# A change to a kernel

A Trainium2 kernel in raw Bass. Each change is traced through the code before it is run; then its result is given, and at the end why.

## The inputs

From the reference program:

~~~python
kernel_name = 'mk_seq_postln_d1_jaxref_r4_95e708'
~~~

The reference program's inputs, by name, type and shape:

~~~text
L0_attn_x: float32 [8, 512, 256]
L0_attn_Wq: float32 [256, 256]
L0_attn_bq: float32 [256]
L0_attn_Wk: float32 [256, 256]
L0_attn_bk: float32 [256]
L0_attn_Wv: float32 [256, 256]
L0_attn_bv: float32 [256]
L0_attn_Wo: float32 [256, 256]
L0_attn_bo: float32 [256]
L0_attn_head_mask: float32 [16]
L0_ffn_wq: float32 [256, 256]
L0_ffn_wk: float32 [256, 256]
L0_ffn_wv: float32 [256, 256]
L0_ffn_wo: float32 [256, 256]
L0_ffn_w_router: float32 [256, 8]
L0_ffn_wg: float32 [8, 256, 704]
L0_ffn_wu: float32 [8, 256, 704]
L0_ffn_wd: float32 [8, 704, 256]
L0_ffn_g1: float32 [256]
L0_ffn_g2: float32 [256]
~~~

## The kernel

This version passes the check below. Parts that the changes do not touch are left out, as marked.

~~~python
from contextlib import ExitStack, contextmanager
import numpy as np
import concourse.bass as bass
from concourse import mybir
ALU = mybir.AluOpType
ACT = mybir.ActivationFunctionType
AX = mybir.AxisListType
F32 = mybir.dt.float32
F16 = mybir.dt.float16
BF16 = mybir.dt.bfloat16
I32 = mybir.dt.int32
ds = bass.ds
P = 128
B, S, D = 8, 512, 256
H, DH = 16, 16
T = B * S
QT = S // P
NT = T // P
KD = D // P
G, HG = 4, 4
E, F = 8, 704
FT = (F + P - 1) // P
FR = F - (FT - 1) * P
SLOT = 256
MT = 2 * T // SLOT + E - 1
SPARE = MT * SLOT
HI = SPARE // P
WP = E * D * F // P // B
LN_EPS, RMS_EPS = 1e-5, 1e-6
NEG = -1.0e30
class Tensors:
    pass
@contextmanager
def stage_semaphores(nc, prefix):
    handles = []
    def sem(name):
        handles.append(nc.alloc_semaphore(name=prefix + name))
        return handles[-1]
    yield sem
    nc.clear_and_free_semaphores(handles)
    nc.all_engine_barrier()
def setup(nc, t, w_in, router_in, first_in, row_in, vec_in):
    with ExitStack() as ctx:
        sem = ctx.enter_context(stage_semaphores(nc, ""))
        w32 = ctx.enter_context(nc.sbuf_tensor("w32", [P, 8, KD, D], F32))
        r32 = ctx.enter_context(nc.sbuf_tensor("r32", [P, KD, E], F32))
        scale = ctx.enter_context(nc.sbuf_tensor("w_scale", [P, 8, KD], F32))
        bv_wide = ctx.enter_context(nc.sbuf_tensor("bv_wide", [P, 2, KD, P], F16))
        ps_bias = ctx.enter_context(nc.psum_tensor("ps_bias", [P, D], F32))
        loaded, filled, scaled, split_hi, split_lo = map(sem, (
            "setup_loaded", "setup_filled", "weight_scale_ready", "weights_hi", "weights_lo"))
        w_loaded = [sem(f"weight_loaded{j}") for j in range(9)]
        others_loaded, bias_mm = sem("others_loaded"), sem("bias_mm")
        bv_hi, bv_lo, bias_out = sem("bv_hi"), sem("bv_lo"), sem("bias_out")
        block = ctx.enter_context(nc.Block())
        mask_loaded, mask_scaled = sem("mask_loaded"), sem("mask_scaled")
        def by_dim(x, o):
            return x[:, o * P // 2:(o + 1) * P // 2].rearrange("p (d i) -> p d i", i=4)
        def by_head(x, o):
            return x.rearrange("p (i o d) -> p o d i", o=2, d=DH)[:, o]
        @block.sync
        def _(sync):
            for dst, src in first_in:
                sync.dma_start(dst, src, allow_slow_non_contiguous=True).then_inc(loaded, 16)
            for j, w in enumerate(w_in):
                if j == 3:
                    for dst, src in row_in:
                        sync.dma_start(dst, src, allow_slow_non_contiguous=True).then_inc(mask_loaded, 16)
                sync.dma_start(w32[:, j], w.rearrange("(k p) n -> p k n", p=P)).then_inc(w_loaded[j], 16)
            sync.dma_start(r32[:], router_in.rearrange("(k p) n -> p k n", p=P)).then_inc(w_loaded[8], 16)
            for dst, src in vec_in:
                sync.dma_start(dst, src, allow_slow_non_contiguous=True).then_inc(others_loaded, 16)
            sync.wait_ge(others_loaded, 16 * len(vec_in))
            sync.wait_ge(bias_out, 3)
        @block.gpsimd
        def _(pool):
            pool.memset(t.ident32[:], 0.0).then_inc(filled, 1)
            pool.memset(t.mask_qk[:], 0.0).then_inc(filled, 1)
            pool.memset(t.mask_kq[:], 0.0).then_inc(filled, 1)
            pool.wait_ge(filled, 3)
# ... lines 81 to 93 stand in the diff
            pe.wait_ge(split_lo, 8)
            pe.wait_ge(bv_hi, KD)
            pe.wait_ge(bv_lo, KD)
            n = 0
            for wh, bh in ((0, 0), (1, 0), (0, 1)):
                for k in range(KD):
                    mm = pe.matmul(ps_bias[:], bv_wide[:, bh, k], t.w_proj[:, 3, wh, k], start=n == 0, stop=n == 5)
                    n += 1
            mm.then_inc(bias_mm, 1)
        @block.vector
        def _(vector):
            vector.memset(scale[:], 1.0).then_inc(scaled, 1)
            vector.wait_ge(scaled, 1)
            vector.memset(scale[:, 0], DH ** -0.5).then_inc(scaled, 1)
            vector.wait_ge(loaded, 16 * len(first_in))
            vector.tensor_scalar(scale[:, 4], t.g1[:], DH ** -0.5, None, ALU.mult).then_inc(scaled, 1)
            for j in (5, 6):
                vector.tensor_copy(scale[:, j], t.g1[:]).then_inc(scaled, 1)
            vector.tensor_scalar(t.bq[:], t.bq[:], DH ** -0.5, None, ALU.mult).then_inc(scaled, 1)
            vector.wait_ge(scaled, 6)
            vector.wait_ge(mask_loaded, 16 * len(row_in))
            vector.tensor_copy(scale[:, 3], t.head_mask[:]).then_inc(mask_scaled, 1)
            for k in range(KD):
                wide = t.bv[:, k:k + 1].broadcast_to([P, P])
                vector.tensor_copy(bv_wide[:, 0, k], wide).then_inc(bv_hi, 1)
                vector.wait_ge(bv_hi, k + 1)
                vector.tensor_tensor(bv_wide[:, 1, k], wide, bv_wide[:, 0, k], ALU.subtract).then_inc(bv_lo, 1)
            vector.wait_ge(mask_scaled, 1)
            for j in range(8):
                for k in range(KD):
                    n = j * KD + k + 1
                    vector.wait_ge(split_hi, n)
                    if j in (0, 1, 4, 5):
                        for c, o in ((0, 0), (0, 1), (1, 0), (1, 1)):
                            part = slice(c * P, (c + 1) * P)
                            low = vector.scalar_tensor_tensor(
                                by_dim(t.w_proj[:, j, 1, k, part], o), by_head(w32[:, j, k, part], o),
                                scale[:, j, k:k + 1], by_dim(t.w_proj[:, j, 0, k, part], o), ALU.mult, ALU.subtract)
                        low.then_inc(split_lo, 1)
                    else:
                        vector.scalar_tensor_tensor(t.w_proj[:, j, 1, k], w32[:, j, k], scale[:, j, k:k + 1],
                                                    t.w_proj[:, j, 0, k], ALU.mult, ALU.subtract).then_inc(split_lo, 1)
            for k in range(KD):
                vector.wait_ge(split_hi, 8 * KD + k + 1)
                vector.tensor_tensor(t.w_router[:, 1, k], r32[:, k], t.w_router[:, 0, k],
                                     ALU.subtract).then_inc(split_lo, 1)
            vector.wait_ge(split_lo, 9 * KD)
            vector.wait_ge(bias_mm, 1)
            vector.wait_ge(others_loaded, 16 * len(vec_in))
            vector.tensor_tensor(t.bo[:], ps_bias[:], t.bo[:], ALU.add).then_inc(bias_out, 1)
            for first in (0, P // 2):
                low_dims = slice(first, first + P // 4)
                vector.tensor_scalar(t.sin[low_dims], t.sin[low_dims], -1.0, None, ALU.mult).then_inc(bias_out, 1)
        @block.scalar
        def _(act):
            act.wait_ge(scaled, 6)
            for j in range(8):
                act.wait_ge(w_loaded[j], 16)
                if j == 3:
                    act.wait_ge(mask_scaled, 1)
                for k in range(KD):
                    if j in (0, 1, 4, 5):
                        for c, o in ((0, 0), (0, 1), (1, 0), (1, 1)):
                            part = slice(c * P, (c + 1) * P)
                            high = act.activation(by_dim(t.w_proj[:, j, 0, k, part], o),
                                                  by_head(w32[:, j, k, part], o), ACT.Copy, scale=scale[:, j, k:k + 1])
                        high.then_inc(split_hi, 1)
                    else:
                        act.activation(t.w_proj[:, j, 0, k], w32[:, j, k], ACT.Copy,
                                       scale=scale[:, j, k:k + 1]).then_inc(split_hi, 1)
            act.wait_ge(w_loaded[8], 16)
            for k in range(KD):
                act.activation(t.w_router[:, 0, k], r32[:, k], ACT.Copy).then_inc(split_hi, 1)
            act.wait_ge(split_hi, 9 * KD)
def attention_tensors(nc, ctx, t):
    sb = lambda n, s, d: ctx.enter_context(nc.sbuf_tensor(n, s, d))
    t.ident_bf = sb("ident_bf", [P, P], BF16)
    t.mask_qk, t.mask_kq = sb("mask_qk", [P, HG, P], BF16), sb("mask_kq", [P, HG, P], BF16)
    t.cos, t.sin = sb("rope_cos", [P, S], F32), sb("rope_sin", [P, S], F32)
    t.w_proj = sb("w_proj", [P, 8, 2, KD, D], F16)
# ... lines 174 to 177 left out
def attention_layers(nc, t, xT_dram, x_dram, x1_dram, matrices):
# ... lines 179 to 187 left out
    at = lambda u, kt: 0 if kt % 2 == 0 else width(u, kt - 1)
# ... lines 189 to 214 left out
    with ExitStack() as ctx:
# ... lines 216 to 218 left out
        ps = lambda n, s, d: ctx.enter_context(nc.psum_tensor("a_" + n, s, d))
# ... lines 220 to 231 left out
        probs = sb("probs", [P, 2, HG, 2 * S], F32)
# ... lines 233 to 249 left out
        ps_s, ps_m = ps("ps_s", [P, 3, S], F32), ps("ps_m", [P, 3, S], F32)
# ... lines 251 to 254 left out
        swapped, cos_out, sin_out, rope_out, qk_hi, qk_lo = map(sem, (
            "swapped", "cos_out", "sin_out", "rope_out", "qk_hi", "qk_lo"))
# ... lines 257 to 266 left out
        part_stored, squared, x_summed, n_out, filled, power_set = map(sem, (
            "part_stored", "squared", "x_summed", "n_out", "filled", "power_set"))
# ... lines 269 to 272 left out
        def score_items(u, quarter):
            if not causal(u):
                return [("whole", 2 * (quarter % 2) + i % 2, 2 * (quarter // 2) + i // 2) for i in range(4)]
            return ((("first", 0, 0), ("first", 1, 0), ("diagonal", 1, 0), ("first", 2, 0)),
                    (("first", 3, 0), ("second", 0, 1), ("diagonal", 0, 0), ("second", 1, 1)),
# ... lines 278 to 281 left out
        def _(sync):
# ... lines 283 to 294 left out
            def swap(h):
                if half(h) and causal(h // 2):
# ... lines 297 to 301 left out
                    for d, s in ((0, m), (m, 0), (2 * m, 3 * m), (3 * m, 2 * m)):
                        sync.dma_start(q_swap[d:d + m], q32[s:s + m, h % 2]).then_inc(swapped, 16)
# ... lines 304 to 308 left out
            def load_qk(h):
                if not half(h):
                    return
                if h == 0:
                    sync.wait_ge(filled, 1)
# ... lines 314 to 316 left out
                for o in range(2):
                    src = qk_dram[h].rearrange("f (o d i) s -> o d f (i s)", o=2, i=4)[o]
                    for n, (q_part, k_part) in enumerate(((0, 3), (0, 2), (1, 2))):
                        first = o * P // 2 + n * DH
                        sync.dma_start(qkx[first:first + DH, :, h % 4].rearrange("p w i s -> p w (i s)"),
                                       src[:, q_part:k_part + 1:k_part - q_part]).then_inc(qk_loaded[h % 4], 16)
            def load_rows(h):
                if half(h):
                    emptied_piece(sync, "rows", h // 2, h % 2)
                    for o in range(2):
                        first = o * P // 2 + 3 * DH
                        sync.dma_start(qkx[first:first + 1, 0, h % 4], rows[4 * o:4 * o + 4, h % 2]
# ... lines 329 to 426 left out
        def _(pool):
# ... lines 428 to 435 left out
            def turn_half(h):
                if half(h) and causal(h // 2):
                    k = h - NH // 2
                    pool.wait_ge(swapped, 64 * (k + 1))
# ... lines 440 to 522 left out
            for i, value in enumerate((-0.5, LN_EPS, RMS_EPS, -1.0)):
# ... lines 524 to 551 left out
        def _(pe):
# ... lines 553 to 582 left out
            def turn_x(u, hl):
                pe.wait_ge(x_loaded, 16 * (u + 1))
                for k in range(KD):
                    for q in range(QT):
                        first = hl * D + k * P
                        mm = pe.transpose(ps_x16[:, k * S + q * P:k * S + (q + 1) * P],
                                          x_parts[:, q, first:first + P], t.ident16[:])
# ... lines 590 to 631 left out
                if piece is None:
                    return
                kind, u, k = piece
                if numbers[piece] > 0:
                    pe.wait_ge(piece_out, numbers[piece])
                if kind == "qk":
                    project(u, k)
                elif kind == "v":
                    project_v(u, k)
                elif kind == "turn":
                    turn_x(u, k)
                elif kind == "rows":
                    turn_maxima(u, k)
                elif kind == "out":
                    project_out(u, k)
                elif kind == "parts":
                    turn_parts(u, k)
                else:
                    route(u)
            def where(n, j):
                o, i = j % 2, 2 * (n % 2) + j // 2
                first = o * P // 2
                return first, (n // 2) % 4, i
            def free_score(n, number):
                h = n // 2
                if number == items(n):
                    pe.wait_ge(rows_loaded[h % 4], 32 * (h // 4 + 1))
                if number >= 3:
                    pe.wait_ge(exp_out, number - 2)
            def free_maximum(n, number):
                h = n // 2
                if number == items(n):
                    pe.wait_ge(qk_loaded[h % 4], 96 * (h // 4 + 1))
                if number >= 3:
                    pe.wait_ge(max_out, number - 2)
            def product(out, n, j, kt, q0, start=True, stop=True, q1=S):
                first, r, pair = where(n, j)
                return pe.matmul(out, kx[first:first + 49, r, pair, kt * P:(kt + 1) * P],
                                 qx[first:first + 49, r, pair, q0:q1], start=start, stop=stop)
            def dot(out, n, j, q, k0, k1, start=True, stop=True):
                first, r, pair = where(n, j)
                return pe.matmul(out, qx[first:first + 48, r, pair, q * P:(q + 1) * P],
                                 kx[first:first + 48, r, pair, k0:k1], start=start, stop=stop)
            def score(n, quarter, i):
                u = n // G
                if not group(n) or i >= len(score_items(u, quarter)):
                    return
                kind, j, k = score_items(u, quarter)[i]
                if kind == "diagonal":
                    return
                number = items(n) + scores_before(u, quarter) + i
                bank = number % 3
                free_score(n, number)
                if kind == "whole":
                    mm = product(ps_s[:, bank], n, j, k, 0)
                elif kind == "first":
                    mm = product(ps_s[:, bank, 0:3 * P], n, j, 0, P)
                else:
                    w = S - (k + 1) * P
                    for a in range(2):
                        mm = product(ps_s[:, bank, a * w:(a + 1) * w], n, 2 * a + j, k, (k + 1) * P)
                mm.then_inc(scores_mm, 1)
            def maximum(n, quarter, i):
                if group(n) and plain(n // G):
                    number = items(n) + 4 * quarter + i
                    free_maximum(n, number)
                    dot(ps_m[:, number % 3], n, (1, 0, 3, 2)[i], quarter, 0, S).then_inc(max_mm, 1)
            def causal_maximum(n, quarter, i):
                if not (group(n) and causal(n // G)):
                    return
                number = items(n) + 3 * quarter + i
                free_maximum(n, number)
                bank, o = number % 3, (1, 0, 0, 1)[quarter]
                if i == 0:
                    q = 2 - quarter // 2
                    for a in range(2):
                        mm = dot(ps_m[:, bank, a * q * P:(a + 1) * q * P], n, 2 * a + o, q, 0, q * P)
                else:
                    mm = dot(ps_m[:, bank, 0:3 * P], n, 2 * (quarter // 2) + o, 3, 0, 3 * P)
                mm.then_inc(max_mm, 1)
# ... lines 712 to 730 stand in the diff
                        kt = 2 * k + a // 2
                        scored = product(ps_s[:, s_bank, part], n, 2 * (a % 2) + o, kt, kt * P,
                                         start=False, stop=a == 3, q1=(kt + 1) * P)
                    if maximum_here:
                        q, j = 2 * (quarter // 2) + a // 2, 2 * (a % 2) + m_half
                        found = dot(ps_m[:, m_bank, part], ahead, j, q, q * P, (q + 1) * P, start=False, stop=a == 3)
                if score_here:
                    scored.then_inc(scores_mm, 1)
                if maximum_here:
                    found.then_inc(max_mm, 1)
            def weigh(n, kt):
                if not group(n):
                    return
                u, g = n // G, n % G
                pe.wait_ge(exp_out, items(n) + 8 if kt < 2 else items(n + 1))
                if kt == 0:
                    emptied_piece(pe, "v", u, 1)
                    if n > 0:
                        pe.wait_ge(o_out, n)
                w, first = width(u, kt), at(u, kt)
                for j in range(HG):
                    mm = pe.matmul(ps_o[32 * j:32 * (j + 1), S - w:S], v_one[:, u % 2, kt, g * HG + j, :],
                                   probs[:, kt // 2, j, first:first + w], start=kt == 0, stop=kt == QT - 1)
                mm.then_inc(pv_mm, 1)
            for n in range(FIRST, LAST):
                for quarter in range(4):
                    for i in range(2):
                        score(n, quarter, i)
                        maximum(n + 3, quarter, i)
                        if i == 0:
                            causal_maximum(n + 3, quarter, 0)
                    a_piece(n, quarter)
                    diagonals(n, n + 3, quarter)
                    for i in range(2, 4):
                        score(n, quarter, i)
                        maximum(n + 3, quarter, i)
                        if i == 3:
                            causal_maximum(n + 3, quarter, 2)
                    if quarter < 2:
                        weigh(n - 1, 2 + quarter)
                    else:
                        weigh(n, quarter - 2)
        @block.scalar
        def _(act):
            def move_qk(u, c):
                h, w = 2 * u + c // 2, c % 2
                filled_piece(act, "qk", u, c)
                if h >= 2:
                    act.wait_ge(qk_lo, h - 1)
                if causal(u):
                    act.activation(q32[:, h % 2, w], ps_x[:], ACT.Copy).then_inc(piece_out, 1)
                else:
                    bias = (t.bk if w else t.bq)[:, c // 2:c // 2 + 1]
                    act.activation(q32[:, h % 2, w], ps_x[:], ACT.Identity, bias=bias).then_inc(piece_out, 1)
            def move_v(u, i):
                filled_piece(act, "v", u, i)
                if u >= 2:
                    act.wait_ge(pv_mm, 16 * (u - 1))
                else:
                    act.wait_ge(filled, 2)
                act.activation(v_one[:, u % 2, 2 * i:2 * i + 2, :, 0:DH],
                               ps_x[:].rearrange("p (k h d) -> p k h d", k=2, d=DH), ACT.Copy).then_inc(piece_out, 1)
            def move_rows(u, c):
                h = 2 * u + c
                filled_piece(act, "rows", u, c)
                if h >= 2:
                    act.wait_ge(rows_loaded[(h - 2) % 4], 32 * ((h - 2) // 4 + 1))
                act.activation(rows[:, h % 2], ps_x16[0:8, 0:S], ACT.Copy).then_inc(piece_out, 1)
            def move_x(u):
                filled_piece(act, "turn", u, 0)
                filled_piece(act, "v", u - 2, 1)
                act.activation(xT[:, u % 2, 0].rearrange("p k s -> p (k s)"), ps_x16[:], ACT.Copy).then_inc(piece_out, 1)
            def move_parts(u):
                filled_piece(act, "parts", u, 0)
                if causal(u - 1):
                    filled_piece(act, "logits", u - 1, 0)
                act.activation(nT[:, 0].rearrange("p k s -> p (k s)"), ps_x16[:], ACT.Copy).then_inc(piece_out, 1)
            def empty_piece(n, i):
                piece = piece_at(n, i)
                if piece is None:
# ... lines 811 to 822 left out
            def exponential(n, quarter, i):
# ... lines 824 to 834 left out
                src = ps_s[:, number % 3]
                if kind == "whole":
                    dst = probs[:, k // 2, j, (k % 2) * S:(k % 2 + 1) * S]
                elif kind == "first":
                    src, dst = src[:, 0:3 * P], probs[:, 0, j, P:S]
                elif kind == "diagonal":
                    gap = at(u, 2 * k + 1)
                    dst = probs[:, k, j:HG:2, 0:2 * gap].rearrange("p j (k q) -> p k j q", k=2)[:, :, :, 0:P]
                    src = src.rearrange("p (k j q) -> p k j q", k=2, j=2)
                else:
                    w, first = S - (k + 1) * P, at(u, k) + P
                    src = src[:, 0:2 * w].rearrange("p (j q) -> p j q", j=2)
                    dst = probs[:, k // 2, j:HG:2, first:first + w]
# ... lines 848 to 906 left out
        def _(vector):
# ... lines 908 to 913 left out
            def row_max(n, quarter, i):
                if group(n) and plain(n // G):
# ... lines 916 to 920 left out
                    take(n, number, shift_max[:, (n // 2) % 2, quarter, j % 2, pair:pair + 1], ps_m[:, number % 3])
            def causal_row_max(n, quarter, i):
# ... lines 923 to 927 left out
                if i == 0:
                    q = 2 - quarter // 2
                    take(n, number, neg_off[:, s, q, o, pair:pair + 2],
                         ps_m[:, bank, 0:2 * q * P].rearrange("p (j k) -> p j k", j=2))
                elif i == 1:
                    q = 2 * (quarter // 2)
                    take(n, number, neg_max[:, s, q:q + 2, 1 - o, pair:pair + 2],
                         ps_m[:, bank].rearrange("p (q j k) -> p q j k", q=2, j=2))
                else:
                    pair += quarter // 2
                    take(n, number, neg_off[:, s, 3, o, pair:pair + 1], ps_m[:, bank, 0:3 * P])
# ... lines 939 to 1025 left out
            vector.memset(kx, 1.0).then_inc(filled, 1)
            vector.memset(v_one[:], 1.0).then_inc(filled, 1)
            vector.memset(neg_off[:], -NEG).then_inc(filled, 1)
            vector.wait_ge(filled, 3)
# ... lines 1030 to 1075 left out
def load_experts(sync, t, experts):
    for e in experts:
# ... lines 1078 to 1085 left out
        for hl in range(2):
            down = t.w_dram[2][hl][e]
            sync.dma_start(t.w_down[:, e, hl, 0:FT - 1],
                           down[0:(FT - 1) * P].rearrange("(k p) n -> p k n", p=P)).then_inc(t.down_loaded, 16)
            sync.dma_start(t.w_down[0:FR, e, hl, FT - 1], down[(FT - 1) * P:F]).then_inc(t.down_loaded, 16)
def route_tokens(nc, t):
    with ExitStack() as ctx:
        sem = ctx.enter_context(stage_semaphores(nc, "r_"))
        sb = lambda n, s, d: ctx.enter_context(nc.sbuf_tensor("r_" + n, s, d))
        ps = lambda n, s, d: ctx.enter_context(nc.psum_tensor("r_" + n, s, d))
# ... lines 1096 to 1101 left out
        both = sb("both", [P, NT, E], F32)
        gap, e_gap, one_more = sb("gap", [P, NT], F32), sb("e_gap", [P, NT], F32), sb("one_more", [P, NT], F32)
        earlier, ones = sb("earlier", [P, P], F32), sb("ones", [P, P], F32)
# ... lines 1105 to 1109 left out
        before, row = sb("before", [P, E, NT], F32), sb("row", [P, NT, E], F32)
# ... lines 1111 to 1136 left out
        def _(pool):
            iota = lambda out, pattern, base, mult: pool.iota(
                out, pattern, base=base, channel_multiplier=mult,
# ... lines 1140 to 1150 left out
            pool.affine_select(out=earlier[:], in_=ones[:], pattern=[[1, P]], compare_op=ALU.is_gt, fill=0.0,
                               base=0, channel_multiplier=-1).then_inc(made, 1)
# ... lines 1153 to 1168 left out
        def _(pe):
# ... lines 1170 to 1176 left out
            for v, values in enumerate((by_tile, by_row)):
# ... lines 1178 to 1186 left out
        def _(vector):
# ... lines 1188 to 1196 left out
            for c in range(2):
# ... lines 1198 to 1202 left out
                if c == 0:
                    chained(vector.scalar_tensor_tensor(flat(left[:]), flat(chosen[:, 0]), NEG, flat(source[:]),
# ... lines 1205 to 1225 left out
            chained(vector.tensor_tensor(row[:], ps_c[:, 0].rearrange("p (k e) -> p k e", e=E),
                                         before[:].rearrange("p e k -> p k e"), ALU.add))
            for c in range(2):
                chained(vector.tensor_tensor(mine[:], row[:], chosen[:, c], ALU.mult))
# ... lines 1230 to 1254 left out
def expert_tiles(nc, t):
    with ExitStack() as ctx:
# ... lines 1257 to 1259 left out
        ps = lambda n, s, d: ctx.enter_context(nc.psum_tensor("e_" + n, s, d))
# ... lines 1261 to 1328 left out
        def _(pe):
# ... lines 1330 to 1355 left out
            def down(r, s):
# ... lines 1357 to 1373 left out
            def tile(r, s, before, following):
# ... lines 1375 to 1379 left out
                if before is not None:
                    down(*before)
# ... lines 1382 to 1393 left out
            down(LAST + 1, 0)
# ... lines 1395 to 1425 left out
        def _(vector):
# ... lines 1427 to 1430 left out
            def tile(r, s, before):
                for i in range(FG):
                    c = s * FG + i
                    bank, turns = c % 2, r * FG + c // 2
                    parts = [(P, slice(0, 2))] if i < FG - 1 else [(P, slice(0, 1)), (FR, slice(1, 2))]
# ... lines 1436 to 1442 left out
                    for rows, m in parts:
                        f = slice(2 * i + m.start, 2 * i + m.stop)
# ... lines 1445 to 1457 left out
def combine(nc, t, out):
    with ExitStack() as ctx:
# ... lines 1460 to 1469 left out
        first, summed, stat_out, aggregated, power, mid_out, rstd_out, shift_out, done = map(sem, (
            "first", "summed", "stat_out", "aggregated", "power", "mid_out", "rstd_out", "shift_out", "done"))
# ... lines 1472 to 1488 left out
        def _(pool):
            for i, value in enumerate((-0.5, LN_EPS, -1.0)):
# ... lines 1491 to 1504 left out
        def _(vector):
            def weigh(b, s, k):
                vector.wait_ge(loaded[s], k * 32 + 32)
                vector.wait_ge(done, before_last(b) * QT)
                for c, ready in enumerate((first, summed)):
                    for q in range(QT):
                        w = t.weight[:, :, ds(b * QT + q, 1)]
                        if c == 1:
                            vector.wait_ge(first, b * QT + (q + 1))
# ... lines 1514 to 1536 left out
def feed_forward_kernel(nc, a, out):
    with ExitStack() as top:
# ... lines 1539 to 1544 left out
        t.w_dram = [[dram(f"w_{name}_{hl}", [E, *shape], F16) for hl in ("hi", "lo")]
                    for name, shape in (("gate", (D, F)), ("up", (D, F)), ("down", (F, D)))]
# ... lines 1547 to 1550 left out
        with ExitStack() as ctx:
            attention_tensors(nc, ctx, t)
            row = lambda x: x.rearrange("(o n) -> o n", o=1).broadcast_to([P, x.shape[0]])
            head_columns = lambda dst, src: [
                (dst[o * P // 2:(o + 1) * P // 2], src.rearrange("(i o d) k -> o d i k", o=2, d=DH)[o]) for o in range(2)]
            setup(nc, t, [a["A_W" + k] for k in "qkvo"] + [a["F_w" + k] for k in "qkvo"], a["w_router"],
# ... lines 1557 to 1561 left out
                  [*head_columns(t.bk, a["bk"]), (t.g2[:, 0], row(a["g2"])), (t.bo[:], row(a["bo"])),
                   *[(x[first:first + P // 2], a[n][0:DH].rearrange("e (o s) -> e o s", o=1).broadcast_to([DH, 4, S]))
                     for x, n in ((t.cos, "cos"), (t.sin, "sin")) for first in (0, P // 2)]])
# ... lines 1565 to 1602 left out
~~~

## The check

Each version is built for the chip and then run in the instruction-level simulator with its race detector on. The run must end, and the outputs must be finite and agree with the reference within bounds. A version can fail by a data race, a semaphore race, a deadlock, NaN or inf, wrong values, a read of memory that it has not written, or a refusal by the build. The simulator fills memory that was never written with NaN and refuses most reads of bytes that still belong to an earlier tile.

## Change 1, to the kernel above

~~~diff
--- before.py
+++ after.py
@@ -81,13 +81,16 @@
             pool.affine_select(out=t.ident32[:], in_=t.ident32[:], pattern=[[-1, P]], compare_op=ALU.not_equal,
                                fill=1.0, base=0, channel_multiplier=1).then_inc(filled, 1)
             for i in range(HG):
-                for x, along, down in ((t.mask_qk, -1, 1), (t.mask_kq, 1, -1)):
-                    pool.affine_select(out=x[:, i], in_=x[:, i], pattern=[[along, P]], compare_op=ALU.is_ge,
-                                       fill=NEG, base=0, channel_multiplier=down).then_inc(filled, 1)
-            pool.wait_ge(filled, 12)
+                pool.affine_select(out=t.mask_kq[:, i], in_=t.mask_kq[:, i], pattern=[[1, P]], compare_op=ALU.is_ge,
+                                   fill=NEG, base=0, channel_multiplier=-1).then_inc(filled, 1)
+                for first, row in ((0, P // 2), (P // 2, 0)):
+                    x = t.mask_qk[first:first + P // 2, i]
+                    pool.affine_select(out=x, in_=x, pattern=[[-1, P]], compare_op=ALU.is_ge,
+                                       fill=NEG, base=row, channel_multiplier=1).then_inc(filled, 1)
+            pool.wait_ge(filled, 16)
             pool.tensor_copy(t.ident16[:], t.ident32[:]).then_inc(filled, 1)
             pool.tensor_copy(t.ident_bf[:], t.ident32[:]).then_inc(filled, 1)
-            pool.wait_ge(filled, 14)
+            pool.wait_ge(filled, 18)
         @block.tensor
         def _(pe):
             pe.wait_ge(split_hi, 8)
@@ -712,19 +715,24 @@
             def diagonals(n, ahead, quarter):
                 score_here = group(n) and causal(n // G)
                 maximum_here = group(ahead) and causal(ahead // G)
-                mask = lambda x: x.rearrange("p i q -> p (i q)")
+                halves = (slice(0, P // 2), slice(P // 2, P))
+                def masked(out, mask, swapped):
+                    for c in range(2):
+                        r = halves[c ^ swapped]
+                        pe.matmul(out[halves[c]], t.ident_bf[r, r], mask[r].rearrange("p i q -> p (i q)"),
+                                  start=True, stop=False)
                 if score_here:
                     i = 2 if quarter < 2 else 1
                     kind, o, k = score_items(n // G, quarter)[i]
                     number = items(n) + scores_before(n // G, quarter) + i
                     s_bank = number % 3
                     free_score(n, number)
-                    pe.matmul(ps_s[:, s_bank], t.ident_bf[:], mask(t.mask_kq[:]), start=True, stop=False)
+                    masked(ps_s[:, s_bank], t.mask_kq[:], 0)
                 if maximum_here:
                     number = items(ahead) + 3 * quarter + 1
                     m_bank, m_half = number % 3, (0, 1, 1, 0)[quarter]
                     free_maximum(ahead, number)
-                    pe.matmul(ps_m[:, m_bank], t.ident_bf[:], mask(t.mask_qk[:]), start=True, stop=False)
+                    masked(ps_m[:, m_bank], t.mask_qk[:], 1)
                 for a in range(4):
                     part = slice(a * P, (a + 1) * P)
                     if score_here:
~~~

### Trace

1. The hunks, in order.
- Setup, GpSimd: the `mask_qk` select becomes two half-partition selects with `base=row` for `(first, row)` in `((0, 64), (64, 0))`. The `mask_kq` select is unchanged. The waits on `filled` go 12→16 and 14→18.
- `diagonals`: new helper `masked(out, mask, swapped)` issues two matmuls, 64 contraction rows and 64 output partitions each, from `t.ident_bf[r, r]` and `mask[r]`, into `out[halves[c]]`.
- `masked(ps_s[:, s_bank], t.mask_kq[:], 0)` replaces one full matmul into a `ps_s` bank.
- `masked(ps_m[:, m_bank], t.mask_qk[:], 1)` replaces one full matmul into a `ps_m` bank.

2. Count of `filled` in setup. Three memsets give 3, the identity select gives 4. Each of the HG = 4 trips now adds 1 + 2 = 3, so 4 + 12 = 16, matching `pool.wait_ge(filled, 16)`. The two copies give 18, matching `wait_ge(filled, 18)`. The old count, 4 + 8 = 12, matches the old constant. Both waits ask for the full total issued so far, so no other mix of increments meets them.

3. Order on GpSimd. Each select reads what a memset wrote, and `pool.wait_ge(filled, 3)` stands between them. The selects touch disjoint bytes: a different `i`, tensor or partition half each time. Start partitions are 0 and 64, the operands are SBUF, and the two halves cover all 128 partitions for every `i`.

4. Contents of `mask_qk`. The old select keeps 0 where p − q ≥ 0 and fills NEG elsewhere. Does the channel index count from the slice's start or from partition 0? The Trainium skill does not say for this instruction. The pairs `(0, 64)` and `(64, 0)` fit a relative index.
- Relative: partitions 0..63 hold 64 + p − q, the old rows 64..127; partitions 64..127 hold p' − q, the old rows 0..63. The halves are swapped.
- Absolute: partitions 64..127 would hold old rows 64..127, and output rows 0..63 would get a wrong mask.
This stays open as a possible wrong-value fault, met only at the final comparison.

5. The product in `masked`. `t.ident_bf[r, r]` is a 64×64 identity block in either half, so `out[halves[c]]` receives `mask[r]` row for row.
- `swapped = 0`: c = 0 reads rows 0..63 into partitions 0..63; c = 1 reads rows 64..127 into 64..127.
- `swapped = 1`: c = 0 reads stored rows 64..127 (old rows 0..63 under the relative index) into partitions 0..63; c = 1 reads stored rows 0..63 into 64..127.
The bank then holds the old mask. The width is HG·P = 512 fp32, 2048 bytes, one bank. Both operands start on the same partition, 0 or 64.

6. Written-bits. Does the second `start=True` clear the first one's bits? The Trainium skill, PSUM — Partial Sum Buffer, gives the cleared region as the bank times the quadrants that the matmul writes. c = 0 writes quadrants 0 and 1, c = 1 writes 2 and 3, so the regions are disjoint. Together they set the bits over 128 partitions × 512 columns, and the later `start=False` products add onto the mask. A strict group check on two starts closed by one `stop=a == 3` would be behaviour that is not printed.

7. Neighbours on TensorE: the row tiles. `where` returns `first = o * P // 2`, so `product` and `dot` run in row tile 0 (rows 0..48) or row tile 64. The same PSUM page says that two TensorE writes from different row tiles of one tiling mode into one bank and quadrant collide unless software synchronises them, while different quadrants of a bank are independent. The old mask matmul used all 128 rows and so shared array rows with every neighbour. Each new one occupies half the rows.

8. The two mask matmuls against each other: row tiles 0 and 64 into one bank, but on partitions 0..63 and 64..127. The quadrants differ, so this pair is clean.

9. Mask matmul against the first accumulating matmul, both flags true. Issue order, as (row tile, bank, partitions):
- M1 (0, s, 0..63), M2 (64, s, 64..127), M3 (64, m, 0..63), M4 (0, m, 64..127).
- Then `scored` at a = 0, row tile 64·o, into `ps_s[:, s_bank, 0:128]` on all 128 partitions, since `kx[..., kt * P:(kt + 1) * P]` has 128 columns.
- Then `found` at a = 0, row tile 64·`m_half`, into `ps_m[:, m_bank, 0:128]`, all partitions.
No wait stands between the last `masked` and the `for a in range(4)` loop; the mask matmuls carry no `then_inc`.

10. Run by quarter. The printed items give o = 1 for quarter 0 (`("diagonal", 1, 0)`) and o = 0 for quarter 1; `m_half` is 0 and 1. Items for quarters 2 and 3 are left out.
- Quarter 0: `scored` in tile 64 writes quadrants 0 and 1 of bank s, written by M1 from tile 0. M3 lies between in tile 64 but on column half 0..63, which it streams while M1 may; `scored` queues behind M2 and M3 on rows 64.., which gives separation in practice, though no semaphore. `found` in tile 0 meets M3 (tile 64) on quadrants 0 and 1 of bank m.
- Quarter 1: `scored` in tile 0 meets M2 on quadrants 2 and 3; `found` in tile 64 meets M4 on quadrants 2 and 3.
The swap arranges the four mask matmuls to fill the four 64×64 array tiles, and a following matmul of 128 columns overlaps two of them. With all four issued, any later matmul follows a same-row-tile mask matmul issued late, which may be accepted as order.

11. The ends of the loop, one flag only. `ahead = n + 3`, so for three groups at the start of the causal range `maximum_here` holds and `score_here` does not, and the reverse at the end. With the maximum only, quarter 0: M3 (tile 64, bank m, partitions 0..63), M4 (tile 0, partitions 64..127), then `found` in tile 0 on all partitions. `found` shares rows with M4 only; it writes quadrants 0 and 1, columns 0..127, which M3 writes from tile 64, two instructions earlier. Quarter 1: `found` in tile 64 directly follows M4 from tile 0 and both write quadrants 2 and 3 of bank m. The Trainium skill, TensorE: Matmul & The Clock Gate, says that matmuls start and end in program order yet overlap across row tiles with starts about 4 ns apart. For row tiles of one tiling mode, end order does not keep a 128-column write out of a 512-column write still streaming. No printed wait separates this pair.

12. Remaining places. `free_score` and `free_maximum` still precede the first write to each bank, so the readers on ScalarE and VectorE are ordered as before. No wait was removed and no space added.

13. Weighing. Counts, bits and values hold under the relative index. The pair of step 11, a half-row mask matmul and the next `dot` from the other row tile in one bank and quadrant with no wait, occurs on every schedule and comes before the output comparison of step 4. The forecast is a PSUM bank conflict, first at the earliest `diagonals` call with `maximum_here` alone.

Verdict before the run: it fails with a data race (chance of passing: 30 in 100).

### Result

The version failed with a data race.

~~~text
RaceCondition: Serialization hazard (Pool instruction with Q7 core 4 reading SBUF partitions 64-79 then Pool instruction with Q7 core 0 reading SBUF partitions 64-79): the earlier instruction is Pool instruction #10 and engine Pool is only synchronized with Pool instructions through #7 when the current instruction issues; two Q7 cores both reading, or both writing, the same 16 SBUF partitions at the same time can corrupt data and hang the Pool engine (seen on trn2 hardware). Make the Pool engine wait for the earlier instruction's completion before it issues the current one.
Earlier instruction:
I-92 :  PL TensorScalarAffineSelect out=[dt.bfloat16@mask_kq_set:[[512, 128], [1, 128]]] in=[R[Pool_val_-246811958_93], dt.bfloat16@mask_kq_set:[[512, 128], [1, 128]]] base=0 pattern=[[1, 128]] channel_multiplier=-1 compare_op=AluOpType.is_ge fill_value=nan  update:S[setup_filled]++1
Current instruction:
I-98 :  PL TensorScalarAffineSelect out=[dt.bfloat16@mask_qk_set+32768:[[512, 64], [1, 128]]] in=[R[Pool_val_-246811958_99], dt.bfloat16@mask_qk_set+32768:[[512, 64], [1, 128]]] base=0 pattern=[[-1, 128]] channel_multiplier=1 compare_op=AluOpType.is_ge fill_value=nan  update:S[setup_filled]++1
~~~

## Trying a fix

The message pairs I-92, the `mask_kq` select over 128 partitions, with I-98, the `mask_qk` select whose offset 32768 = 64 × 512 starts it at partition 64. A Pool instruction counts Q7 cores from its start partition, so partitions 64-79 belong to core 4 in I-92 and to core 0 in I-98. Step 3 looked only at bytes. The change's pair `(P // 2, 0)` introduces this start, and only `wait_ge(filled, 3)` precedes it. The full identity select meets the same upper select, and each upper select meets the next trip's `mask_kq` select. The repair must finish all selects that start at 0 before any that starts at 64: 3 memsets + 1 identity + 4 `mask_kq` + 4 lower halves = 12. Splitting the loop there needs one wait instead of two per trip; wait 16 already guards the copies.

~~~diff
--- before.py
+++ after.py
@@ -84,5 +84,8 @@
                 pool.affine_select(out=t.mask_kq[:, i], in_=t.mask_kq[:, i], pattern=[[1, P]], compare_op=ALU.is_ge,
                                    fill=NEG, base=0, channel_multiplier=-1).then_inc(filled, 1)
-                for first, row in ((0, P // 2), (P // 2, 0)):
+            for first, row in ((0, P // 2), (P // 2, 0)):
+                if first:
+                    pool.wait_ge(filled, 12)
+                for i in range(HG):
                     x = t.mask_qk[first:first + P // 2, i]
                     pool.affine_select(out=x, in_=x, pattern=[[-1, P]], compare_op=ALU.is_ge,
~~~

At wait 12 every select from partition 0 has completed; the four upper selects then use the same core for the same partitions among themselves, and wait 16 closes them before the full copies. The total stays 16, then 18. What remains is what the first fault may have hidden: the mask matmuls and the next product in different row tiles of one bank, and the relative channel index. The first weighs most. Chance of passing: 76 in 100.

The patched version passed the check.

The run confirms that the one wait at 12 is enough for the checker; the patched version was not run on a chip. The patch cures the hazard and keeps the half selects and `masked`. "The repair must finish all selects that start at 0" is too strong: the lower halves cover partitions 0-63 and share none with the upper ones, so only their overlap with the upper halves is given up.

## Why change 1 failed

The message gives the rule: two Q7 cores must not both read, or both write, the same 16 SBUF partitions at once, whichever tensors they touch. Before change 1 every select started at partition 0, so each group kept one core. The Trainium skill, GPSIMD Engine Reference, agrees that consecutive Pool instructions are no barrier between cores. On trn2 the hazard is real; whether the cores meet depends on timing.

The trace in hindsight. The outcome was reached by a wrong cause. Step 3 held the faulty lines and cleared them on "disjoint bytes", which is true but does not cover two cores on the same partitions.

Step 13 is false: "a PSUM bank conflict, first at the earliest `diagonals` call". The first failure is in `setup`. The patched version keeps `diagonals` unchanged, so the checker accepts step 11's pair. That does not clear the pair on a chip, where the patched version was not run. Step 11 rested on left-out lines (`group`, `causal`).

The counts 16 and 18 of step 2 hold. In the simulator, the patched version is consistent with step 4's relative index but does not prove it, since the printed code uses `mask_qk` only for the row maxima in `ps_m`; the check raises no objection to step 6's two starts.

To carry over. When a change gives a GpSimd compute instruction another start partition, compare it with the GpSimd compute instructions before and after it that touch any of the same groups of 16 partitions. Where the start partitions give such a group to different cores, and both instructions read it or both write it, a wait for the earlier one's completion or an explicit drain must stand between them. Different tensors and disjoint bytes do not close this check.
